# A change to a kernel

A Trainium2 kernel in Tile for eight cores. Each change is traced through the code before it is run; then its result is given, and at the end why.

## The inputs

From the reference program:

~~~python
kernel_name = 'mk_conv_seq_d1_conv_nchw256_3f3193'
~~~

The reference program's inputs, by name, type and shape, before any split over the cores:

~~~text
x: bfloat16 [32, 256, 28, 28]
L0_conv_w_conv1: bfloat16 [256, 256, 4, 3]
L0_conv_w_center: bfloat16 [256, 256, 1, 1]
L0_conv_b_center: bfloat16 [256]
L0_conv_gamma: bfloat16 [256]
L0_conv_beta: bfloat16 [256]
~~~

## The kernel

This version passes the check below.

~~~python
import ml_dtypes
import numpy as np
from concourse import mybir, bass
from concourse.libnrt import PhysicalAddress
from concourse.replica_groups import get_dma_mask_from_physical, logical_to_physical_core_id
BF = mybir.dt.bfloat16
F32 = mybir.dt.float32
ALU = mybir.AluOpType
ACTF = mybir.ActivationFunctionType
ENG = mybir.EngineType
EPS = 1e-5
NI = 4
HW = 784
def input_shard_spec():
    return {"x": (("core_a", "core_b", "hbm"), None, None, None)}
TAPS = [(-1, 1.0), (1, 1.0), (2, 1.0), (4, 1.0), (5, 1.0), (0, 1 / 2), (3, 1 / 2),
        (7, 1 / 11), (10, 1 / 11), (8, 1 / 11), (11, 1 / 11), (6, 1 / 14), (9, 1 / 14)]
VALID = [(0, 28, 0, 28), (0, 27, 0, 28), (0, 27, 1, 28), (1, 28, 0, 28), (1, 28, 0, 27),
         (0, 28, 0, 27), (0, 28, 1, 28),
         (0, 26, 0, 28), (2, 28, 0, 28), (0, 27, 2, 28), (1, 28, 0, 26), (0, 28, 0, 26), (0, 28, 2, 28)]
SHIFT = [(0, 0), (1, 0), (1, -1), (-1, 0), (-1, 1)]
WBATCH = [(0, 1), (1, 5), (5, 7), (7, 11), (11, 13)]
ORDER = [0, 1, 2, 3, 4, 5, 6, 7, 8, 9, 10, 11, 12]
GROUPS = [(0, 128, 1), (128, 64, 2), (192, 32, 4), (224, 32, 4)]
def kernel(tc, ins, outs):
    nc = tc.nc
    x = ins["x"].rearrange("i c h w -> c i (h w)")
    w1 = ins["L0_conv_w_conv1"]
    wc = ins["L0_conv_w_center"]
    out = outs[0].rearrange("i c h w -> i c (h w)")
    ident_np = np.eye(128, dtype=np.float32)
    sel_np = np.zeros((128, 3, 128), np.float32)
    p = np.arange(128)
    for k, (m, wgt) in enumerate([(128, 1 / 8), (64, 1 / 16), (32, 1 / 32)]):
        sel_np[:, k, :] = ((p[:, None] % m) == (p[None, :] % m)) * wgt
    ident_d = nc.inline_tensor(ident_np.astype(ml_dtypes.bfloat16))
    sel_d = nc.inline_tensor(sel_np.reshape(128, 384))
    with (
        tc.sbuf_pool(name="sb", bufs=1) as pool,
        tc.sbuf_pool(name="rot", bufs=2) as rot,
        tc.psum_pool(name="ps", bufs=1) as pp,
        tc.tile_pool(name="dr", bufs=1, space=bass.MemoryType.DRAM) as dpool,
    ):
        xc = [pool.tile([128, 2, HW], BF, name=f"xc{i}") for i in range(NI)]
        xp = [pool.tile([128, 2, 30, 32], BF, name=f"xp{i}") for i in range(2)]
        v2 = [pool.tile([128, 2, 29, 28], BF, name=f"v2_{i}") for i in range(NI)]
        S = [[pool.tile([128, 2, VALID[t][1] - VALID[t][0], VALID[t][3] - VALID[t][2]], BF, name=f"s{t}_{i}")
              for i in range(NI)] for t in range(7, 13)]
        h2 = pool.tile([128, 2, 36, 32], BF, name="h2")
        h3 = pool.tile([128, 2, 36, 30], BF, name="h3")
        h5s = [pool.tile([128, 2, 36, 28], BF, name=f"h5_{k}") for k in range(2)]
        b32s = [pool.tile([128, 2, 33, 30], BF, name=f"b32_{k}") for k in range(2)]
        b33 = pool.tile([128, 2, 30, 30], BF, name="b33")
        b34 = pool.tile([128, 2, 31, 30], BF, name="b34")
        wraw = [[pool.tile([128, 128, 12], BF, name=f"wraw{ct}", tag=f"wraw{ct}") for ct in range(2)] for o in range(2)]
        wcr = pool.tile([128, 2, 256], BF, name="wcr")
        wt = [[pool.tile([128, 2 * (b - a), 128], BF, name=f"wt{o}_{a}") for (a, b) in WBATCH] for o in range(2)]
        ident = pool.tile([128, 128], BF, name="ident")
        sel = pool.tile([128, 3, 128], F32, name="sel")
        warm = pool.tile([128, 512], BF, name="warm")
        ones8 = pool.tile([8, 1], F32, name="ones8")
        eps_t = pool.tile([128, 1], F32, name="eps_t")
        convA = pool.tile([128, NI, HW], BF, name="convA")
        prm = pool.tile([3, 256], BF, name="prm")
        prmx = pool.tile([3, 4, 128], BF, name="prmx")
        par = pool.tile([128, 4, 3], F32, name="par")
        ys = [pool.tile([128, n, HW], BF, name=f"y{g}") for g, n in enumerate((4, 2, 1, 1))]
        res = [None] + [pool.tile([128, n, HW], BF, name=f"res{g}") for g, n in ((1, 2), (2, 1), (3, 1))]
        rs = [pool.tile([8, 256], F32, name=f"rs{g}") for g in range(4)]
        recv = [dpool.tile([8, 128, 4 // GROUPS[g][2], HW], BF, name=f"recv{g}") for g in range(4)]
        nc.sync.dma_start(out=xc[0][:], in_=x[:, 0, :].rearrange("(k p) f -> p k f", p=128))
        nc.scalar.dma_start(out=ident[:], in_=nc_const(nc, ident_d))
        nc.scalar.dma_start(out=wcr[:], in_=wc.rearrange("(o p) c h w -> p o (c h w)", p=128))
        w1r = w1.rearrange("o c h w -> o c (h w)")
        for ct in range(2):
            nc.sync.dma_start(out=wraw[0][ct][:], in_=w1r[0:128, ct * 128:ct * 128 + 128, :])
        for i in range(1, NI):
            nc.sync.dma_start(out=xc[i][:], in_=x[:, i, :].rearrange("(k p) f -> p k f", p=128))
        for ct in range(2):
            nc.sync.dma_start(out=wraw[1][ct][:], in_=w1r[128:256, ct * 128:ct * 128 + 128, :])
        nc.scalar.dma_start(out=sel[:].rearrange("p a b -> p (a b)"), in_=nc_const(nc, sel_d))
        for k, nm in enumerate(("gamma", "beta", "b_center")):
            nc.scalar.dma_start(out=prm[k:k + 1, :], in_=ins["L0_conv_" + nm].rearrange("(a c) -> a c", a=1))
        for pr in range(2):
            nc.scalar.dma_start(out=res[1][:, pr, :], in_=ins["x"][2 * pr:2 * pr + 2, 128:192].rearrange("i c h w -> i c (h w)"))
        for g in (2, 3):
            c0 = GROUPS[g][0]
            nc.scalar.dma_start(out=res[g][:, 0, :], in_=ins["x"][:, c0:c0 + 32].rearrange("i c h w -> i c (h w)"))
        nc.vector.memset(xp[0][:], 0.0)
        for t, n in ((h2, 36), (h3, 36)):
            nc.gpsimd.memset(t[:, :, 0:4, :], 0.0)
            nc.gpsimd.memset(t[:, :, 32:36, :], 0.0)
        for k in range(2):
            nc.gpsimd.memset(b32s[k][:, :, 0:2, :], 0.0)
            nc.gpsimd.memset(b32s[k][:, :, 31:33, :], 0.0)
            nc.gpsimd.memset(h5s[k][:, :, 0:4, :], 0.0)
            nc.gpsimd.memset(h5s[k][:, :, 32:36, :], 0.0)
        nc.vector.memset(warm[:], 0.0)
        nc.vector.memset(xp[1][:], 0.0)
        nc.vector.memset(ones8[:], 1.0)
        nc.vector.memset(eps_t[:], EPS)
        def prep_weights(o):
            for bi, (a, b) in enumerate(WBATCH):
                pt = pp.tile([128, 1024], BF, name="wps", tag="conv", bufs=7)
                n = 0
                for t in range(a, b):
                    for ct in range(2):
                        bn = TAPS[t][0]
                        src = wcr[:, o, ct * 128:ct * 128 + 128] if bn < 0 else wraw[o][ct][:, :, bn]
                        nc.tensor.transpose(pt[:, n * 128:n * 128 + 128], src, ident[:])
                        n += 1
                nc.scalar.activation(wt[o][bi][:].rearrange("p a b -> p (a b)"), pt[:, 0:n * 128], ACTF.Copy, scale=TAPS[a][1])
        def wblk(o, t, ct, c0, n):
            for bi, (a, b) in enumerate(WBATCH):
                if a <= t < b:
                    return wt[o][bi][:, 2 * (t - a) + ct, c0:c0 + n]
        def add(o_, a_, b_):
            nc.vector.tensor_tensor(o_, a_, b_, ALU.add)
        def pad_image(i):
            X = xp[i % 2][:, :, 1:29, 2:30]
            src = xc[i][:].rearrange("p k (r c) -> p k r c", c=28)
            if i == 0:
                nc.vector.tensor_copy(X, src)
            else:
                nc.scalar.activation(X, src, ACTF.Copy)
        def pair_rows(i):
            src = xc[i][:].rearrange("p k (r c) -> p k r c", c=28)
            nc.gpsimd.tensor_tensor(v2[i][:, :, 1:28, :], src[:, :, 0:27, :], src[:, :, 1:28, :], ALU.add)
            nc.gpsimd.tensor_copy(v2[i][:, :, 0:29:28, :], src[:, :, 0:28:27, :])
        def pool_image(i):
            X = xp[i % 2]
            b32, h5 = b32s[i % 2], h5s[i % 2]
            gadd = lambda o_, a_, b_: nc.gpsimd.tensor_tensor(o_, a_, b_, ALU.add)
            add(h2[:, :, 4:32, 0:31], X[:, :, 1:29, 0:31], X[:, :, 1:29, 1:32])
            add(h3[:, :, 4:32, :], h2[:, :, 4:32, 0:30], X[:, :, 1:29, 2:32])
            add(b32[:, :, 2:31, :], h3[:, :, 3:32, :], h3[:, :, 4:33, :])
            add(h5[:, :, 4:32, :], h2[:, :, 4:32, 0:28], h3[:, :, 4:32, 2:30])
            gadd(S[0][i][:], b32[:, :, 5:31, 1:29], h5[:, :, 8:34, 0:28])
            gadd(S[1][i][:], b32[:, :, 2:28, 1:29], h5[:, :, 2:28, 0:28])
            add(b33[:], b32[:, :, 1:31, :], h3[:, :, 4:34, :])
            add(b34[:], b32[:, :, 0:31, :], b32[:, :, 2:33, :])
            add(S[2][i][:], b33[:, :, 3:30, 0:26], h2[:, :, 8:35, 0:26])
            add(S[3][i][:], b33[:, :, 0:27, 4:30], h2[:, :, 1:28, 5:31])
            add(S[4][i][:], b34[:, :, 3:31, 4:30], h2[:, :, 8:36, 5:31])
            add(S[5][i][:], b34[:, :, 0:28, 0:26], h2[:, :, 0:28, 0:26])
        def moving(t, ct, i, r0, r1):
            a, b, c0, c1 = VALID[t]
            if t < 5:
                dy, dx = SHIFT[t]
                return xc[i][:, ct].rearrange("p (r c) -> p r c", c=28)[:, r0 + dy:r1 + dy, c0 + dx:c1 + dx]
            if t == 5:
                return v2[i][:, ct, r0 + 1:r1 + 1, c0 + 1:c1 + 1]
            if t == 6:
                return v2[i][:, ct, r0:r1, c0 - 1:c1 - 1]
            return S[t - 7][i][:, ct, r0 - a:r1 - a, :]
        def new_tile():
            return pp.tile([128, 512], F32, name="cps", tag="conv", bufs=7)
        def conv_taps(ps, g, imgs, h, taps):
            c0, n, par_imgs = GROUPS[g]
            for t in taps:
                a, b, x0, x1 = VALID[t]
                r0, r1 = max(a, 14 * h), min(b, 14 * h + 14)
                for ct in range(2):
                    for j, i in enumerate(imgs):
                        o_ = ps[j * n:(j + 1) * n, 0:392].rearrange("p (r c) -> p r c", c=28)[:, r0 - 14 * h:r1 - 14 * h, x0:x1]
                        kw = {} if n == 128 else dict(tile_position=(0, j * n))
                        nc.tensor.matmul(o_, lhsT=wblk(c0 // 128, t, ct, c0 % 128, n), rhs=moving(t, ct, i, r0, r1),
                                         start=(t == 0 and ct == 0), stop=(t == ORDER[-1] and ct == 1), **kw)
        groups = [list(range(8))]
        with tc.manual_schedule(engines={ENG.PE, ENG.DVE, ENG.Activation, ENG.Pool}), tc.collective(replica_groups=groups, shared_outs=[r[:] for r in rs] + [r[:] for r in recv], sems=8) as cc:
            def send_stats(g, st):
                mv = pool.tile([128, 2], F32, name=f"mv{g}")
                nc.vector.bn_aggr(mv[:], st[:].rearrange("p a b -> p (a b)"))
                nc.vector.scalar_tensor_tensor(mv[:, 1:2], mv[:, 0:1], mv[:, 0:1], mv[:, 1:2], ALU.mult, ALU.add)
                pr = pp.tile([128, 512], F32, name="sps", tag="stat", bufs=1)
                k = min(g, 2)
                for q in range(2):
                    nc.tensor.matmul(pr[0:1, q * 128:q * 128 + 128], lhsT=mv[:, q:q + 1], rhs=sel[:, k, :], start=True, stop=True)
                row = pool.tile([1, 256], F32, name=f"row{g}")
                nc.scalar.activation(row[:], pr[0:1, 0:256], ACTF.Copy)
                inc = cc.remote_dma_broadcast_einops(rs[g][:], row[:], remote_sem=cc.sems[g], repeat="R p f -> S (R p) f")
                cc.wait_inc(cc.sems[g], inc, acquire=[rs[g][:]])
            def coefficients(g):
                pt = pp.tile([128, 512], F32, name="sps2", tag="stat", bufs=1)
                for q in range(2):
                    nc.tensor.matmul(pt[:, q:q + 1], lhsT=rs[g][:, q * 128:q * 128 + 128], rhs=ones8[:], start=True, stop=True)
                tot = pool.tile([128, 8], F32, name=f"tot{g}")
                nc.vector.tensor_copy(tot[:, 0:2], pt[:, 0:2])
                m, e2, nv, sd, a, nm, sh = (tot[:, q:q + 1] for q in range(7))
                nc.vector.scalar_tensor_tensor(nv, m, m, e2, ALU.mult, ALU.subtract)
                nc.vector.tensor_scalar(nv, nv, 0.0, -1.0, ALU.min, ALU.mult)
                nc.scalar.activation(sd, nv, ACTF.Sqrt, bias=eps_t[:])
                nc.vector.tensor_tensor(nm, m, par[:, g, 2:3], ALU.add)
                nc.vector.tensor_tensor(nm, par[:, g, 2:3], nm, ALU.subtract)
                nc.vector.reciprocal(sd, sd)
                nc.vector.tensor_tensor(a, sd, par[:, g, 0:1], ALU.mult)
                nc.vector.scalar_tensor_tensor(sh, nm, a, par[:, g, 1:2], ALU.mult, ALU.add)
                return a, sh
            def epilogue(g, a, sh, k, src, resid):
                z = rot.tile([128, 392], F32, name="z", bufs=3)
                nc.vector.scalar_tensor_tensor(z[:], src, a, resid, ALU.mult, ALU.add)
                dst = ys[g][:].rearrange("p i f -> p (i f)")[:, k * 392:(k + 1) * 392]
                nc.scalar.activation(dst, z[:], ACTF.Relu, bias=sh)
            def deliver(g):
                c0, n, par_imgs = GROUPS[g]
                nj = 4 // par_imgs
                for arm in tc.SwitchCoreId([ENG.Pool, ENG.SP], n=128):
                    r = arm.logical % 8
                    if r == 0:
                        cc.wait_entry_barrier(synchronizes=[])
                        if par_imgs == 1:
                            nc.sync.dma_start(out=out[0:4, c0:c0 + n, :].rearrange("i c f -> c i f"), in_=ys[g][:])
                        else:
                            for q in range(nj):
                                nc.sync.dma_start(out=out[par_imgs * q:par_imgs * (q + 1), c0:c0 + n, :], in_=ys[g][:, q, :])
                        tot = 0
                        for s in range(1, 8):
                            sp = arm.logical + s
                            m = get_dma_mask_from_physical(logical_to_physical_core_id(sp), arm.pa.phys)
                            tot += bin(m).count("1")
                        cc.wait_inc(cc.sems[4 + g], tot, acquire=[recv[g][:]])
                        for q in range(nj):
                            for i in range(par_imgs):
                                k = q * par_imgs + i
                                nc.sync.dma_start(
                                    out=out[4 + k:32:4, c0:c0 + n, :].rearrange("s c f -> c s f"),
                                    in_=recv[g][1:8, i * n:(i + 1) * n, q, :].rearrange("s c f -> c s f"))
                    else:
                        dst = PhysicalAddress.from_phys(logical_to_physical_core_id(arm.logical - r))
                        m = get_dma_mask_from_physical(arm.pa.phys, dst.phys)
                        o_ = recv[g][r]
                        cc.remote_dma(o_, ys[g][:], remote_sem=cc.sems[4 + g], pid=dst.pnc, routing_id=dst.rid, dma_engine_mask=m)
            wps = pp.tile([128, 512], F32, name="wps0", tag="stat", bufs=1)
            for _ in range(10):
                nc.tensor.matmul(wps[:], lhsT=warm[:, 0:128], rhs=warm[:], start=True, stop=True)
            pad_image(0)
            prep_weights(0)
            pad_image(1)
            for i in range(NI):
                pair_rows(i)
            pool_image(0)
            L0, L1 = ORDER[:7], ORDER[7:]
            A = {}
            for i, h in ((0, 0), (0, 1), (1, 0), (1, 1)):
                A[i, h] = new_tile()
                conv_taps(A[i, h], 0, [i], h, L0)
            prep_weights(1)
            for i, h in ((2, 0), (2, 1), (3, 0)):
                A[i, h] = new_tile()
                conv_taps(A[i, h], 0, [i], h, L0)
            pad_image(2)
            pool_image(1)
            pad_image(3)
            pool_image(2)
            for g, (c0, n, reps) in enumerate(GROUPS):
                for j in range(reps):
                    nc.scalar.activation(prmx[:, g, j * n:(j + 1) * n], prm[:, c0:c0 + n], ACTF.Copy)
            ppar = pp.tile([128, 512], F32, name="ppar", tag="stat", bufs=1)
            for g in range(4):
                nc.tensor.matmul(ppar[:, 3 * g:3 * g + 3], lhsT=prmx[:, g, :], rhs=ident[0:3, 0:3], start=True, stop=True)
            nc.scalar.activation(par[:].rearrange("p a b -> p (a b)"), ppar[:, 0:12], ACTF.Copy)
            def finish_A(i, h):
                conv_taps(A[i, h], 0, [i], h, L1)
                nc.scalar.activation(convA[:, i, 392 * h:392 * h + 392], A[i, h][:, 0:392], ACTF.Copy)
            finish_A(0, 0)
            finish_A(0, 1)
            A[3, 1] = new_tile()
            conv_taps(A[3, 1], 0, [3], 1, L0)
            finish_A(1, 0)
            finish_A(1, 1)
            pool_image(3)
            stA = pool.tile([128, 8, 6], F32, name="stA")
            for i in (2, 3):
                for h in range(2):
                    finish_A(i, h)
            for i in range(NI):
                for h in range(2):
                    nc.vector.bn_stats(stA[:, 2 * i + h, :], convA[:, i, 392 * h:392 * h + 392])
            def close(g):
                a, sh = coefficients(g)
                for k, src in enumerate(srcs[g]):
                    if g == 0:
                        i, h = k // 2, k % 2
                        resid = xc[i][:, 0, 392 * h:392 * h + 392]
                    else:
                        resid = res[g][:].rearrange("p i f -> p (i f)")[:, k * 392:(k + 1) * 392]
                    epilogue(g, a, sh, k, src, resid)
                deliver(g)
            srcs = {0: [convA[:, i, 392 * h:392 * h + 392] for i in range(NI) for h in range(2)]}
            stats = {0: stA}
            for g in range(1, 4):
                c0, n, par_imgs = GROUPS[g]
                nj = 4 // par_imgs
                srcs[g] = []
                stats[g] = pool.tile([128, 2 * nj, 6], F32, name=f"st{g}")
                for k in range(2 * nj):
                    q, h = k // 2, k % 2
                    imgs = list(range(q * par_imgs, (q + 1) * par_imgs))
                    ps = new_tile()
                    if k == 0:
                        conv_taps(ps, g, imgs, h, ORDER[:4])
                        send_stats(g - 1, stats[g - 1])
                        conv_taps(ps, g, imgs, h, ORDER[4:])
                    elif k == 1:
                        conv_taps(ps, g, imgs, h, ORDER[:8])
                        close(g - 1)
                        conv_taps(ps, g, imgs, h, ORDER[8:])
                    else:
                        conv_taps(ps, g, imgs, h, ORDER)
                    nc.vector.bn_stats(stats[g][:, k, :], ps[:, 0:392])
                    srcs[g].append(ps[:, 0:392])
            send_stats(3, stats[3])
            close(3)
def nc_const(nc, t):
    return t[:, :]
~~~

## The check

Each version is built for the chip and then run in the instruction-level simulator with its race detector on. The run must end, and the outputs must be finite and agree with the reference within bounds. A version can fail by a data race, a semaphore race, a deadlock, NaN or inf, wrong values, a read of memory that it has not written, or a refusal by the build. The simulator fills memory that was never written with NaN and refuses most reads of bytes that still belong to an earlier tile. Tile gives a tile its slot at its first write; tiles of one tag take their slots in the order in which the code first writes them, while other ready work may be reordered; a deadlock over slots is found when the kernel is built.

## Change 1, to the kernel above

~~~diff
--- before.py
+++ after.py
@@ -42,16 +42,15 @@
         tc.tile_pool(name="dr", bufs=1, space=bass.MemoryType.DRAM) as dpool,
     ):
         xc = [pool.tile([128, 2, HW], BF, name=f"xc{i}") for i in range(NI)]
-        xp = [pool.tile([128, 2, 30, 32], BF, name=f"xp{i}") for i in range(2)]
         v2 = [pool.tile([128, 2, 29, 28], BF, name=f"v2_{i}") for i in range(NI)]
         S = [[pool.tile([128, 2, VALID[t][1] - VALID[t][0], VALID[t][3] - VALID[t][2]], BF, name=f"s{t}_{i}")
-              for i in range(NI)] for t in range(7, 13)]
-        h2 = pool.tile([128, 2, 36, 32], BF, name="h2")
-        h3 = pool.tile([128, 2, 36, 30], BF, name="h3")
-        h5s = [pool.tile([128, 2, 36, 28], BF, name=f"h5_{k}") for k in range(2)]
-        b32s = [pool.tile([128, 2, 33, 30], BF, name=f"b32_{k}") for k in range(2)]
-        b33 = pool.tile([128, 2, 30, 30], BF, name="b33")
-        b34 = pool.tile([128, 2, 31, 30], BF, name="b34")
+              for i in range(NI)] for t in (7, 9, 11)]
+        b32 = [pool.tile([128, 2, 33, 32], BF, name=f"b32_{i}") for i in range(NI)]
+        b33 = [pool.tile([128, 2, 30, 32], BF, name=f"b33_{i}") for i in range(NI)]
+        b34 = [pool.tile([128, 2, 31, 32], BF, name=f"b34_{i}") for i in range(NI)]
+        h2s = [pool.tile([128, 2, 36, 32], BF, name=f"h2_{k}") for k in range(2)]
+        h5s = [pool.tile([128, 2, 36, 32], BF, name=f"h5_{k}") for k in range(2)]
+        h3 = pool.tile([128, 2, 36, 32], BF, name="h3")
         wraw = [[pool.tile([128, 128, 12], BF, name=f"wraw{ct}", tag=f"wraw{ct}") for ct in range(2)] for o in range(2)]
         wcr = pool.tile([128, 2, 256], BF, name="wcr")
         wt = [[pool.tile([128, 2 * (b - a), 128], BF, name=f"wt{o}_{a}") for (a, b) in WBATCH] for o in range(2)]
@@ -68,37 +67,46 @@
         res = [None] + [pool.tile([128, n, HW], BF, name=f"res{g}") for g, n in ((1, 2), (2, 1), (3, 1))]
         rs = [pool.tile([8, 256], F32, name=f"rs{g}") for g in range(4)]
         recv = [dpool.tile([8, 128, 4 // GROUPS[g][2], HW], BF, name=f"recv{g}") for g in range(4)]
-        nc.sync.dma_start(out=xc[0][:], in_=x[:, 0, :].rearrange("(k p) f -> p k f", p=128))
-        nc.scalar.dma_start(out=ident[:], in_=nc_const(nc, ident_d))
+        def load_x(eng, i):
+            eng.dma_start(out=xc[i][:], in_=x[:, i, :].rearrange("(k p) f -> p k f", p=128))
+        nc.sync.dma_start(out=ident[:], in_=nc_const(nc, ident_d))
+        load_x(nc.sync, 0)
         nc.scalar.dma_start(out=wcr[:], in_=wc.rearrange("(o p) c h w -> p o (c h w)", p=128))
         w1r = w1.rearrange("o c h w -> o c (h w)")
         for ct in range(2):
             nc.sync.dma_start(out=wraw[0][ct][:], in_=w1r[0:128, ct * 128:ct * 128 + 128, :])
         for i in range(1, NI):
-            nc.sync.dma_start(out=xc[i][:], in_=x[:, i, :].rearrange("(k p) f -> p k f", p=128))
+            load_x(nc.sync, i)
+        for i in (2, 3):
+            nc.sync.dma_start(out=v2[i][:, :, 0:28, :].rearrange("p k r c -> p k (r c)"),
+                              in_=x[:, i, :].rearrange("(k p) f -> p k f", p=128))
         for ct in range(2):
             nc.sync.dma_start(out=wraw[1][ct][:], in_=w1r[128:256, ct * 128:ct * 128 + 128, :])
-        nc.scalar.dma_start(out=sel[:].rearrange("p a b -> p (a b)"), in_=nc_const(nc, sel_d))
         for k, nm in enumerate(("gamma", "beta", "b_center")):
-            nc.scalar.dma_start(out=prm[k:k + 1, :], in_=ins["L0_conv_" + nm].rearrange("(a c) -> a c", a=1))
+            nc.sync.dma_start(out=prm[k:k + 1, :], in_=ins["L0_conv_" + nm].rearrange("(a c) -> a c", a=1))
+        nc.sync.dma_start(out=sel[:].rearrange("p a b -> p (a b)"), in_=nc_const(nc, sel_d))
         for pr in range(2):
-            nc.scalar.dma_start(out=res[1][:, pr, :], in_=ins["x"][2 * pr:2 * pr + 2, 128:192].rearrange("i c h w -> i c (h w)"))
+            nc.sync.dma_start(out=res[1][:, pr, :], in_=ins["x"][2 * pr:2 * pr + 2, 128:192].rearrange("i c h w -> i c (h w)"))
         for g in (2, 3):
             c0 = GROUPS[g][0]
-            nc.scalar.dma_start(out=res[g][:, 0, :], in_=ins["x"][:, c0:c0 + 32].rearrange("i c h w -> i c (h w)"))
-        nc.vector.memset(xp[0][:], 0.0)
-        for t, n in ((h2, 36), (h3, 36)):
-            nc.gpsimd.memset(t[:, :, 0:4, :], 0.0)
-            nc.gpsimd.memset(t[:, :, 32:36, :], 0.0)
-        for k in range(2):
-            nc.gpsimd.memset(b32s[k][:, :, 0:2, :], 0.0)
-            nc.gpsimd.memset(b32s[k][:, :, 31:33, :], 0.0)
-            nc.gpsimd.memset(h5s[k][:, :, 0:4, :], 0.0)
-            nc.gpsimd.memset(h5s[k][:, :, 32:36, :], 0.0)
+            nc.sync.dma_start(out=res[g][:, 0, :], in_=ins["x"][:, c0:c0 + 32].rearrange("i c h w -> i c (h w)"))
         nc.vector.memset(warm[:], 0.0)
-        nc.vector.memset(xp[1][:], 0.0)
         nc.vector.memset(ones8[:], 1.0)
         nc.vector.memset(eps_t[:], EPS)
+        for k in range(2):
+            nc.vector.memset(h2s[k][:], 0.0)
+        nc.vector.memset(h3[:, :, 3:4, 0:30], 0.0)
+        nc.vector.memset(h3[:, :, 32:34, 0:30], 0.0)
+        def borders(i):
+            if i < 2:
+                nc.gpsimd.memset(h5s[i][:, :, 2:4, :], 0.0)
+                nc.gpsimd.memset(h5s[i][:, :, 32:34, :], 0.0)
+                nc.gpsimd.memset(h5s[i][:, :, 4:32, 28:32], 0.0)
+            nc.gpsimd.memset(b32[i][:, :, 0:2, :], 0.0)
+            nc.gpsimd.memset(b32[i][:, :, 31:33, :], 0.0)
+            nc.gpsimd.memset(b32[i][:, :, 2:31, 30:32], 0.0)
+            nc.gpsimd.memset(b33[i][:, :, :, 30:32], 0.0)
+            nc.gpsimd.memset(b34[i][:, :, :, 30:32], 0.0)
         def prep_weights(o):
             for bi, (a, b) in enumerate(WBATCH):
                 pt = pp.tile([128, 1024], BF, name="wps", tag="conv", bufs=7)
@@ -116,33 +124,37 @@
                     return wt[o][bi][:, 2 * (t - a) + ct, c0:c0 + n]
         def add(o_, a_, b_):
             nc.vector.tensor_tensor(o_, a_, b_, ALU.add)
-        def pad_image(i):
-            X = xp[i % 2][:, :, 1:29, 2:30]
-            src = xc[i][:].rearrange("p k (r c) -> p k r c", c=28)
-            if i == 0:
-                nc.vector.tensor_copy(X, src)
+        def rows(t):
+            return t.rearrange("p k (r c) -> p k r c", c=28)
+        def flat(t, a, n):
+            return t.rearrange("p k r c -> p k (r c)")[:, :, a:a + n]
+        def pair_rows(i):
+            src = rows(xc[i][:])
+            if i < 2:
+                nc.gpsimd.tensor_tensor(v2[i][:, :, 1:28, :], src[:, :, 0:27, :], src[:, :, 1:28, :], ALU.add)
+                nc.gpsimd.tensor_copy(v2[i][:, :, 0:29:28, :], src[:, :, 0:28:27, :])
             else:
-                nc.scalar.activation(X, src, ACTF.Copy)
-        def pair_rows(i):
-            src = xc[i][:].rearrange("p k (r c) -> p k r c", c=28)
-            nc.gpsimd.tensor_tensor(v2[i][:, :, 1:28, :], src[:, :, 0:27, :], src[:, :, 1:28, :], ALU.add)
-            nc.gpsimd.tensor_copy(v2[i][:, :, 0:29:28, :], src[:, :, 0:28:27, :])
+                nc.gpsimd.dma_start(out=flat(v2[i][:], 28, 756), in_=xc[i][:, :, 0:756], accum_op=ALU.add)
+                nc.gpsimd.tensor_copy(v2[i][:, :, 28, :], src[:, :, 27, :])
+        def edges(i):
+            nc.scalar.activation(h2s[i % 2][:, :, 4:32, 1:30:28], rows(xc[i][:])[:, :, :, 0:28:27], ACTF.Copy)
         def pool_image(i):
-            X = xp[i % 2]
-            b32, h5 = b32s[i % 2], h5s[i % 2]
-            gadd = lambda o_, a_, b_: nc.gpsimd.tensor_tensor(o_, a_, b_, ALU.add)
-            add(h2[:, :, 4:32, 0:31], X[:, :, 1:29, 0:31], X[:, :, 1:29, 1:32])
-            add(h3[:, :, 4:32, :], h2[:, :, 4:32, 0:30], X[:, :, 1:29, 2:32])
-            add(b32[:, :, 2:31, :], h3[:, :, 3:32, :], h3[:, :, 4:33, :])
-            add(h5[:, :, 4:32, :], h2[:, :, 4:32, 0:28], h3[:, :, 4:32, 2:30])
-            gadd(S[0][i][:], b32[:, :, 5:31, 1:29], h5[:, :, 8:34, 0:28])
-            gadd(S[1][i][:], b32[:, :, 2:28, 1:29], h5[:, :, 2:28, 0:28])
-            add(b33[:], b32[:, :, 1:31, :], h3[:, :, 4:34, :])
-            add(b34[:], b32[:, :, 0:31, :], b32[:, :, 2:33, :])
-            add(S[2][i][:], b33[:, :, 3:30, 0:26], h2[:, :, 8:35, 0:26])
-            add(S[3][i][:], b33[:, :, 0:27, 4:30], h2[:, :, 1:28, 5:31])
-            add(S[4][i][:], b34[:, :, 3:31, 4:30], h2[:, :, 8:36, 5:31])
-            add(S[5][i][:], b34[:, :, 0:28, 0:26], h2[:, :, 0:28, 0:26])
+            X = rows(xc[i][:])
+            h2, h5 = h2s[i % 2], h5s[i % 2]
+            B2, B3, B4 = b32[i], b33[i], b34[i]
+            add(h2[:, :, 4:32, 2:29], X[:, :, :, 0:27], X[:, :, :, 1:28])
+            add(h3[:, :, 4:32, 0:28], h2[:, :, 4:32, 0:28], X)
+            nc.vector.tensor_copy(h3[:, :, 4:32, 28:30], h2[:, :, 4:32, 28:30])
+            add(h5[:, :, 4:32, 0:28], h2[:, :, 4:32, 0:28], h3[:, :, 4:32, 2:30])
+            add(B2[:, :, 2:31, 0:30], h3[:, :, 3:32, 0:30], h3[:, :, 4:33, 0:30])
+            nc.gpsimd.tensor_tensor(S[0][i][:], B2[:, :, 5:31, 1:29], h5[:, :, 8:34, 0:28], ALU.add)
+            add(B3[:, :, :, 0:30], B2[:, :, 1:31, 0:30], h3[:, :, 4:34, 0:30])
+            add(B4[:, :, :, 0:30], B2[:, :, 0:31, 0:30], B2[:, :, 2:33, 0:30])
+            add(S[1][i][:], B3[:, :, 3:30, 0:26], h2[:, :, 8:35, 0:26])
+            add(S[2][i][:], B4[:, :, 3:31, 4:30], h2[:, :, 8:36, 5:31])
+            nc.gpsimd.dma_start(out=flat(B2[:], 2 * 32 + 1, 25 * 32 + 28), in_=flat(h5[:], 2 * 32, 25 * 32 + 28), accum_op=ALU.add)
+            nc.gpsimd.dma_start(out=flat(B3[:], 4, 26 * 32 + 26), in_=flat(h2[:], 32 + 5, 26 * 32 + 26), accum_op=ALU.add)
+            nc.gpsimd.dma_start(out=flat(B4[:], 0, 27 * 32 + 26), in_=flat(h2[:], 0, 27 * 32 + 26), accum_op=ALU.add)
         def moving(t, ct, i, r0, r1):
             a, b, c0, c1 = VALID[t]
             if t < 5:
@@ -152,7 +164,13 @@
                 return v2[i][:, ct, r0 + 1:r1 + 1, c0 + 1:c1 + 1]
             if t == 6:
                 return v2[i][:, ct, r0:r1, c0 - 1:c1 - 1]
-            return S[t - 7][i][:, ct, r0 - a:r1 - a, :]
+            if t == 8:
+                return b32[i][:, ct, r0 - a + 2:r1 - a + 2, 1:29]
+            if t == 10:
+                return b33[i][:, ct, r0 - a:r1 - a, 4:30]
+            if t == 12:
+                return b34[i][:, ct, r0 - a:r1 - a, 0:26]
+            return S[(t - 7) // 2][i][:, ct, r0 - a:r1 - a, :]
         def new_tile():
             return pp.tile([128, 512], F32, name="cps", tag="conv", bufs=7)
         def conv_taps(ps, g, imgs, h, taps):
@@ -233,12 +251,16 @@
             wps = pp.tile([128, 512], F32, name="wps0", tag="stat", bufs=1)
             for _ in range(10):
                 nc.tensor.matmul(wps[:], lhsT=warm[:, 0:128], rhs=warm[:], start=True, stop=True)
-            pad_image(0)
+            act0 = pool.tile([1, 1], F32, name="act0")
+            nc.scalar.activation(act0[:], eps_t[0:1, :], ACTF.Sqrt)
+            borders(0)
+            pair_rows(0)
+            edges(0)
             prep_weights(0)
-            pad_image(1)
-            for i in range(NI):
-                pair_rows(i)
+            edges(1)
             pool_image(0)
+            borders(1)
+            pair_rows(1)
             L0, L1 = ORDER[:7], ORDER[7:]
             A = {}
             for i, h in ((0, 0), (0, 1), (1, 0), (1, 1)):
@@ -248,10 +270,13 @@
             for i, h in ((2, 0), (2, 1), (3, 0)):
                 A[i, h] = new_tile()
                 conv_taps(A[i, h], 0, [i], h, L0)
-            pad_image(2)
             pool_image(1)
-            pad_image(3)
+            pair_rows(2)
+            pair_rows(3)
+            borders(2)
+            edges(2)
             pool_image(2)
+            borders(3)
             for g, (c0, n, reps) in enumerate(GROUPS):
                 for j in range(reps):
                     nc.scalar.activation(prmx[:, g, j * n:(j + 1) * n], prm[:, c0:c0 + n], ACTF.Copy)
@@ -268,6 +293,7 @@
             conv_taps(A[3, 1], 0, [3], 1, L0)
             finish_A(1, 0)
             finish_A(1, 1)
+            edges(3)
             pool_image(3)
             stA = pool.tile([128, 8, 6], F32, name="stA")
             for i in (2, 3):
~~~

### Trace

1. The hunks, in order.
 - Tiles: `xp` goes. `S` keeps t = 7, 9, 11. `b32`, `b33`, `b34` become one per image, 32 columns wide. `h2s` and `h5s` come in pairs, and `h3` widens to 32.
 - Loads: most scalar DMAs move to sync. `v2[2]` and `v2[3]` rows 0:28 are now loaded from `x`. Memsets move into `borders(i)` and vector memsets.
 - Helpers: `pad_image` goes; `rows`, `flat` and `edges` arrive. `pair_rows` uses an accumulating Pool DMA for i ≥ 2. `pool_image` is rebuilt with three accumulating DMAs.
 - `moving`: taps 8, 10, 12 read `b32`, `b33`, `b34`; taps 7, 9, 11 read `S[(t - 7) // 2]`.
 - Main sequence: `act0`, `borders`, `edges` and `pair_rows` calls are placed anew.

2. Space. Removed per partition: xp 7680, S 4·4·(728+702+728) = 34528, h2 4608, h3 4320, h5 8064, b32 7920, b33 3600, b34 3720, in all 74440 bytes. Added: b32 16896, b33 15360, b34 15872, h2s 9216, h5s 9216, h3 4608, in all 71168. The sum shrinks; `act0` is tiny.

3. Is `h2` the same without padding? Formerly column c held X[c]+X[c+1], with x column j at X column j+2: column 1 = x0, columns 2..28 = x[c-2]+x[c-1], column 29 = x27, columns 0 and 30 zero. Now `add(h2[:, :, 4:32, 2:29], ...)` gives columns 2..28, `edges` writes `1:30:28`, that is columns 1 and 29, and the full memset of `h2s[k]` supplies the zeros. For h3, columns 0..27 add x and columns 28, 29 copy h2, as X is zero there. Rows 3, 32 and 33 of h3 are memset over 0:30, and no later read passes column 30. The values agree.

4. Do the flat accumulations touch unwritten bytes or shift wrongly?
 - B2: destination 65..892 is row 2 column 1 to row 27 column 28; source 64..891 is h5 row 2 column 0 to row 27 column 27. Wrapped h5 columns 28..31 are zero from `borders(0)` and `borders(1)` (rows 2:4 whole, 4:32 by columns). B2 columns 30:32 are memset. Result: b32[2:28, 1:29] + h5[2:28, 0:28], the old S[1].
 - B3: destination 4..861, source 37..894, so row 0 column 4 receives h2 row 1 column 5, the old S[3]. Columns 0..3 receive wrapped values, but tap 10 reads 4:30 only, and `S[1][i]` reads columns 0:26 of B3 earlier in program order.
 - B4: 0..889 on both sides, the old S[5]; columns 26 and up are not read by tap 12, and `S[2][i]` has read 4:30 before the DMA.
 All bytes are written first.

5. Are these DMAs legal? They are issued from Pool, without a cast, and the Trainium skill (DMA page) ties per-element accumulation during DMA to SWDGE, which is GpSimd. That page also warns that an accumulate loses a write landing between its read and its write. Here every earlier writer or reader of B2, B3 and B4 precedes in the code, and Tile draws those dependencies from the tiles. The destinations name each element once. The three destinations are different tiles.

6. Reuse of `h2s[i % 2]`: `edges(2)` and `pool_image(2)` write h2s[0] after the DMAs of `pool_image(0)` read it; Tile's write-after-read edge covers it. `edges(3)` follows `pool_image(1)` likewise. `borders(i)` stands before `pool_image(i)` for each i: 0 early, 1 after `pool_image(0)`, 2 before `pool_image(2)`, 3 before `pool_image(3)`. That order holds.

7. `moving` indices. t = 8 has a = 2: rows r0..r1 of b32, columns 1:29. t = 10 has a = 1: b33 rows r0-1, columns 4:30. t = 12 has a = 0: b34, columns 0:26. S indices 0, 1, 2 match the shapes 26×28, 27×26, 28×26. All correct.

8. Who completes `v2` before its first read? Taps 5 and 6 read it, and `L0 = ORDER[:7]` is taps 0..6, so both belong to the first pass. For images 0 and 1, `pair_rows(0)` and `pair_rows(1)` come before the loop over (0,0), (0,1), (1,0), (1,1). That is in order.

9. For images 2 and 3 the code runs `for i, h in ((2, 0), (2, 1), (3, 0)):` with `conv_taps(A[i, h], 0, [i], h, L0)`, then `pool_image(1)`, and only then `pair_rows(2)` and `pair_rows(3)`. Formerly all four `pair_rows` stood before these convolutions. At the reads, the only earlier writer of `v2[2]` is the sync load into rows 0:28.
 - (2,0), tap 5: r0, r1 = 0, 14, reading `v2[i][:, ct, 1:15, ...]`. Those rows hold plain x, without the row above, because the accumulating DMA is later in the code. Finite, but not the pair sum.
 - (2,1), tap 5: VALID[5] = (0, 28, 0, 27), r0, r1 = 14, 28, reading rows 15:29. Row 28 is written only by `nc.gpsimd.tensor_copy(v2[i][:, :, 28, :], src[:, :, 27, :])` inside `pair_rows(2)`, later.

10. Could Tile defer the matmul until `pair_rows(2)`? Dependencies follow the traced order: the matmul comes first, so the Pool DMA and copy get a write-after-read edge behind it. PE is also under `tc.manual_schedule`. Nothing makes the matmul wait for a later writer. Could row 28 be initialised otherwise? No memset touches `v2`, and the load stops at row 28 exclusive. The read meets never-written bytes.

11. Remaining places. `act0` reads `eps_t`, memset earlier, and its output is not used. The `conv` tag keeps its order of first writes, seven live A tiles as before. (3,1) runs after `pair_rows(3)` and is sound; (3,0) has the plain-x fault on rows 0..14.

12. Weighing. The order in step 9 is fixed on every schedule. Image 2's lower half reads row 28 of `v2[2]` before any write, which a simulator that tracks unwritten memory meets during the first pass. The plain-x rows would give wrong values, but those show only at the final comparison; NaN in the output would be the consequence of the same unwritten read. The forecast is a failure by a read of never-written memory.

Verdict before the run: it reads memory that it has not written, or goes out of bounds (chance of passing: 4 in 100).

### Result

The version read memory that it had not written, or went out of bounds.

~~~text
concourse.bass_interp.WorkerFailure: Worker process crashed during simulation: 1 (exit code 1), 2 (exit code 1), 3 (exit code 1), 4 (exit code 1), 5 (exit code 1), 6 (exit code 1), 7 (exit code 1), 8 (exit code 1)
Worker 1 raised RuntimeError: Attempt to read data for sbuf tensor v2_2_113 (id: 12) accessed memory that's partially uninitialized
(The other workers' errors are in this exception's `raised`, and on stderr.)
~~~

## Trying a fix

Step 9 found this: `v2_2` in the message is `v2[2]`, and "partially uninitialized" fits rows 15:29 at (2,1), tap 5, with row 28 unwritten. `pair_rows(2)` and `pair_rows(3)` must precede that loop, which also mends the plain-x rows of (2,0) and (3,0).

~~~diff
--- before.py
+++ after.py
@@ -268,10 +268,10 @@
                 conv_taps(A[i, h], 0, [i], h, L0)
             prep_weights(1)
+            pair_rows(2)
+            pair_rows(3)
             for i, h in ((2, 0), (2, 1), (3, 0)):
                 A[i, h] = new_tile()
                 conv_taps(A[i, h], 0, [i], h, L0)
             pool_image(1)
-            pair_rows(2)
-            pair_rows(3)
             borders(2)
             edges(2)
~~~

With both calls ahead of the loop, the matmuls follow the accumulating DMA and the copy of row 28, so rows 0..28 are written and summed. No tile is added. The new waits lead back only to the loads of `xc` and `v2`, which precede the `wraw[1]` loads, so no cycle appears. The remaining risk is a hidden fault in the three accumulations of `pool_image`, but their ranges check out in step 4. Chance of passing: 88 in 100.

The patched version passed the check.

The run confirms that the read of unwritten bytes is gone and the values hold in the simulator; the patched version was not run on a chip. It cures the fault. In the forecast, "lead back only to the loads" is false: Pool keeps code order, so the pair sums also stand behind the Pool work of `pool_image(0)`. "Rows 0..28 are written and summed" is too wide: rows 1 to 27 hold sums, and rows 0 and 28 hold plain `x`, as in the first kernel. Given up: `pool_image(1)`'s Pool work now follows them. Directly after `pair_rows(1)` would serve too.

## Why change 1 failed

Tile draws dependencies from the traced order, so a later writer waits for an earlier reader and not the reverse. Before the change, all four `pair_rows` calls stood ahead of the convolution loops.

A chip would be harmed too: by the code the matmuls would take plain `x` rows for (2,0), (2,1) and (3,0), and whatever row 28 holds for (2,1) (not run).

The trace in hindsight. Step 9 decided it, finding the late `pair_rows(2)` and row 28 without a writer.

Step 4 holds where it ends "All bytes are written first". The B4 source, `flat(h2[:], 0, 27 * 32 + 26)`, is covered by the full memset of `h2s`, and the destinations are covered by the vector adds over columns 0:30 and the memsets in `borders(i)`.

Step 11 is false in part: "the plain-x fault on rows 0..14" for (3,0). Tap 5 reads rows 1 to 14 and tap 6 reads rows 0 to 13 there, but row 0 of `v2` is plain `x` in the first kernel too, by its copy into `v2[i][:, :, 0:29:28, :]`, so the fault is on rows 1 to 14 only.

The result settles the doubt in step 10: the read did come before the late copy. The second fault, plain `x` for pair sums, is absent from the patched version.

To carry over. When a producer call is moved in traced Tile code, check for each tile it writes that every reader that needs the new values, including loops over later images, still stands after it; a partial load into the same tile does not make the remaining row written.
